# Hidden-layer ReLU split between the Scalar and Vector engines, and a new split of the last transposed-x1 evacuations

A Trainium2 kernel in raw Bass, reviewed for correctness before it was run.

## The reference

~~~python
import numpy as np
import jax
import jax.numpy as jnp
def _softmax(x, axis=-1):
    return jax.nn.softmax(x, axis=axis)
def _gelu(x):
    return jax.nn.gelu(x, approximate=True)
def _silu(x):
    return jax.nn.silu(x)
def _sigmoid(x):
    return jax.nn.sigmoid(x)
def _layernorm(x, axis=-1, eps=1e-05):
    m = jnp.mean(x, axis=axis, keepdims=True)
    v = jnp.var(x, axis=axis, keepdims=True)
    return (x - m) / jnp.sqrt(v + eps)
def _scatter_add(tgt, idx, src, axis=0):
    return tgt.at[idx].add(src)
def _segment_sum(src, seg, n):
    return jax.ops.segment_sum(src, seg, n)
kernel_name = 'mk_xattn_ffn_d1_seqx_r8_5f9640'
def setup_inputs(seed: int=0):
    np.random.seed(seed)
    _w = jnp.asarray
    def _rec_inputs():
        import jax
        import jax.numpy as jnp
        _rk = jax.random.key(seed)
        x = -0.000125 + 0.9999 * jax.random.normal(jax.random.fold_in(_rk, 1), (64, 128, 128), jnp.float32)
        _lenS = 128 - jax.random.randint(jax.random.fold_in(_rk, 7), (64,), 0, max(1, 128 // 4) + 1, jnp.int32)
        _lenS2 = 77 - jax.random.randint(jax.random.fold_in(_rk, 8), (64,), 0, max(1, 77 // 4) + 1, jnp.int32)
        _ctx_768P = jax.random.normal(jax.random.fold_in(_rk, 11), (64, 16, 96), jnp.float32)
        _ctx_768c = jax.random.dirichlet(jax.random.fold_in(_rk, 511), 0.3 * jnp.ones((16,), jnp.float32), (64, 77))
        _ctx_768t = jnp.einsum('bsk,bkd->bsd', _ctx_768c, _ctx_768P)
        _ctx_768t = _ctx_768t * jax.lax.rsqrt(jnp.mean(jnp.square(_ctx_768t)) + 1e-12) * 0.953939
        ctx_768 = -7.36909e-05 + 0.999899 * (_ctx_768t + 0.3 * jax.random.normal(jax.random.fold_in(_rk, 611), (64, 77, 96), jnp.float32))
        return (x, ctx_768)
    x, ctx_768 = _rec_inputs()
    def _L0_xattn_setup():
        import jax, jax.numpy as jnp
        import numpy as np
        import math
        E = 128
        EV = 128
        FFN = 512
        DINO = 96
        B, S, P = (64, 64, 32)
        def bitnet_linear(x, W, b):
            w_scale = jnp.maximum(jnp.mean(jnp.abs(W)), 1e-05)
            qW = jnp.sign(W) * (jnp.abs(W) > 0.5 * w_scale).astype(W.dtype)
            i_scale = jnp.maximum(jnp.max(jnp.abs(x)), 1e-08) / 127.0
            qx = jnp.clip(jnp.round(x / i_scale), -128.0, 127.0)
            out = jnp.einsum('...i,oi->...o', qx, qW) * (w_scale * i_scale)
            return out + b
        key = jax.random.key(seed)
        ks = iter(jax.random.split(key, 32))
        def lin_w(fin, fout):
            return jax.random.normal(next(ks), (fout, fin), jnp.float32) * math.sqrt(2.0 / fin)
        return {'text_embeddings': jax.random.normal(next(ks), (B, S, E), jnp.float32), 'dinov2_features': jax.random.normal(next(ks), (B, P, DINO), jnp.float32), 'W_d2v': lin_w(DINO, EV), 'b_d2v': jnp.zeros((EV,), jnp.float32), 'W_img': lin_w(EV, E), 'b_img': jnp.zeros((E,), jnp.float32), 'W_txt': lin_w(E, E), 'b_txt': jnp.zeros((E,), jnp.float32), 'W_att0': lin_w(E, E // 2), 'b_att0': jnp.zeros((E // 2,), jnp.float32), 'W_att1': lin_w(E, E // 2), 'b_att1': jnp.zeros((E // 2,), jnp.float32), 'W_f1': lin_w(2 * E, FFN), 'b_f1': jnp.zeros((FFN,), jnp.float32), 'W_f2': lin_w(FFN, E), 'b_f2': jnp.zeros((E,), jnp.float32)}
    _L0_xattn_all = _L0_xattn_setup()
    _L0_xattn_in = {k: v for k, v in _L0_xattn_all.items() if k in ('W_d2v', 'b_d2v', 'W_img', 'b_img', 'W_txt', 'b_txt', 'W_att0', 'b_att0', 'W_att1', 'b_att1', 'W_f1', 'b_f1', 'W_f2', 'b_f2')}
    del _L0_xattn_all
    def _L0_ffn_setup():
        import math
        import jax, jax.numpy as jnp
        import numpy as np
        D_MODEL = 128
        D_FF = 512
        N_EXPERTS = 8
        CAPACITY_FACTOR = 1.25
        L, B = (64, 8)
        def _route(tokens, router_w):
            T = tokens.shape[0]
            E = router_w.shape[0]
            capacity = int(math.ceil(T / E * CAPACITY_FACTOR))
            logits = tokens @ router_w.T
            probs = jax.nn.softmax(logits, axis=-1)
            top1_idx = jnp.argmax(probs, axis=-1)
            top1_prob = jnp.max(probs, axis=-1)
            order = jnp.lexsort((-top1_prob, top1_idx))
            sorted_e = top1_idx[order]
            counts = jnp.bincount(top1_idx, length=E)
            start = jnp.cumsum(counts) - counts
            pos_in_group = jnp.arange(T) - start[sorted_e]
            keep_sorted = pos_in_group < capacity
            keep = jnp.zeros((T,), bool).at[order].set(keep_sorted)
            return jnp.where(keep, top1_idx, 0).astype(jnp.int32)
        key = jax.random.key(seed)
        ks = jax.random.split(key, 6)
        s_in = 1.0 / math.sqrt(D_MODEL)
        s_ff = 1.0 / math.sqrt(D_FF)
        return {'x': jax.random.normal(ks[0], (L, B, D_MODEL), dtype=jnp.float32), 'router_w': jax.random.uniform(ks[1], (N_EXPERTS, D_MODEL), minval=-s_in, maxval=s_in), 'W1': jax.random.uniform(ks[2], (N_EXPERTS, D_MODEL, D_FF), minval=-s_in, maxval=s_in), 'b1': jax.random.uniform(ks[3], (N_EXPERTS, D_FF), minval=-s_in, maxval=s_in), 'W2': jax.random.uniform(ks[4], (N_EXPERTS, D_FF, D_MODEL), minval=-s_ff, maxval=s_ff), 'b2': jax.random.uniform(ks[5], (N_EXPERTS, D_MODEL), minval=-s_ff, maxval=s_ff)}
    _L0_ffn_all = _L0_ffn_setup()
    _L0_ffn_in = {k: v for k, v in _L0_ffn_all.items() if k in ('router_w', 'W1', 'b1', 'W2', 'b2')}
    del _L0_ffn_all
    return {'x': x, 'ctx_768': ctx_768, 'L0_xattn_W_d2v': _L0_xattn_in['W_d2v'], 'L0_xattn_b_d2v': _L0_xattn_in['b_d2v'], 'L0_xattn_W_img': _L0_xattn_in['W_img'], 'L0_xattn_b_img': _L0_xattn_in['b_img'], 'L0_xattn_W_txt': _L0_xattn_in['W_txt'], 'L0_xattn_b_txt': _L0_xattn_in['b_txt'], 'L0_xattn_W_att0': _L0_xattn_in['W_att0'], 'L0_xattn_b_att0': _L0_xattn_in['b_att0'], 'L0_xattn_W_att1': _L0_xattn_in['W_att1'], 'L0_xattn_b_att1': _L0_xattn_in['b_att1'], 'L0_xattn_W_f1': _L0_xattn_in['W_f1'], 'L0_xattn_b_f1': _L0_xattn_in['b_f1'], 'L0_xattn_W_f2': _L0_xattn_in['W_f2'], 'L0_xattn_b_f2': _L0_xattn_in['b_f2'], 'L0_ffn_router_w': _L0_ffn_in['router_w'], 'L0_ffn_W1': _L0_ffn_in['W1'], 'L0_ffn_b1': _L0_ffn_in['b1'], 'L0_ffn_W2': _L0_ffn_in['W2'], 'L0_ffn_b2': _L0_ffn_in['b2']}
def reference(x, ctx_768, L0_xattn_W_d2v, L0_xattn_b_d2v, L0_xattn_W_img, L0_xattn_b_img, L0_xattn_W_txt, L0_xattn_b_txt, L0_xattn_W_att0, L0_xattn_b_att0, L0_xattn_W_att1, L0_xattn_b_att1, L0_xattn_W_f1, L0_xattn_b_f1, L0_xattn_W_f2, L0_xattn_b_f2, L0_ffn_router_w, L0_ffn_W1, L0_ffn_b1, L0_ffn_W2, L0_ffn_b2):
    import jax
    import jax.numpy as jnp
    def _L0_xattn_ref(text_embeddings, dinov2_features, W_d2v, b_d2v, W_img, b_img, W_txt, b_txt, W_att0, b_att0, W_att1, b_att1, W_f1, b_f1, W_f2, b_f2):
        import jax, jax.numpy as jnp
        import numpy as np
        import math
        E = 128
        EV = 128
        FFN = 512
        DINO = 96
        B, S, P = (64, 64, 32)
        def bitnet_linear(x, W, b):
            w_scale = jnp.maximum(jnp.mean(jnp.abs(W)), 1e-05)
            qW = jnp.sign(W) * (jnp.abs(W) > 0.5 * w_scale).astype(W.dtype)
            i_scale = jnp.maximum(jnp.max(jnp.abs(x)), 1e-08) / 127.0
            qx = jnp.clip(jnp.round(x / i_scale), -128.0, 127.0)
            out = jnp.einsum('...i,oi->...o', qx, qW) * (w_scale * i_scale)
            return out + b
        b, s, e = text_embeddings.shape
        vis = bitnet_linear(dinov2_features, W_d2v, b_d2v)
        image_embeds = bitnet_linear(vis, W_img, b_img)
        fused = bitnet_linear(text_embeddings, W_txt, b_txt)
        inv_sqrt_e = 1.0 / math.sqrt(e)
        for Wa, ba in ((W_att0, b_att0), (W_att1, b_att1)):
            kv = bitnet_linear(image_embeds, Wa, ba)
            k = jnp.concatenate([kv, kv], axis=-1)
            scores = jnp.einsum('bse,bpe->bsp', fused, k) * inv_sqrt_e
            attn = jax.nn.softmax(scores, axis=-1)
            fused = fused + 0.1 * jnp.einsum('bsp,bpe->bse', attn, k)
        avg_img = jnp.mean(image_embeds, axis=1, keepdims=True)
        concatenated = jnp.concatenate([fused, jnp.broadcast_to(avg_img, (b, s, e))], axis=-1)
        h = jax.nn.relu(bitnet_linear(concatenated, W_f1, b_f1))
        return bitnet_linear(h, W_f2, b_f2)
    def _L0_ffn_ref(x, router_w, W1, b1, W2, b2):
        import math
        import jax, jax.numpy as jnp
        import numpy as np
        D_MODEL = 128
        D_FF = 512
        N_EXPERTS = 8
        CAPACITY_FACTOR = 1.25
        L, B = (64, 8)
        def _route(tokens, router_w):
            T = tokens.shape[0]
            E = router_w.shape[0]
            capacity = int(math.ceil(T / E * CAPACITY_FACTOR))
            logits = tokens @ router_w.T
            probs = jax.nn.softmax(logits, axis=-1)
            top1_idx = jnp.argmax(probs, axis=-1)
            top1_prob = jnp.max(probs, axis=-1)
            order = jnp.lexsort((-top1_prob, top1_idx))
            sorted_e = top1_idx[order]
            counts = jnp.bincount(top1_idx, length=E)
            start = jnp.cumsum(counts) - counts
            pos_in_group = jnp.arange(T) - start[sorted_e]
            keep_sorted = pos_in_group < capacity
            keep = jnp.zeros((T,), bool).at[order].set(keep_sorted)
            return jnp.where(keep, top1_idx, 0).astype(jnp.int32)
        Lx, Bx, D = x.shape
        T = Lx * Bx
        E = router_w.shape[0]
        tokens = x.reshape(T, D)
        final_e = _route(tokens, router_w)
        out = jnp.zeros_like(tokens)
        for e in range(E):
            h = jax.nn.relu(tokens @ W1[e] + b1[e])
            y = h @ W2[e] + b2[e]
            out = out + jnp.where((final_e == e)[:, None], y, 0.0)
        return out.reshape(Lx, Bx, D)
    x = x + _L0_xattn_ref(_layernorm(x, axis=-1), ctx_768, L0_xattn_W_d2v, L0_xattn_b_d2v, L0_xattn_W_img, L0_xattn_b_img, L0_xattn_W_txt, L0_xattn_b_txt, L0_xattn_W_att0, L0_xattn_b_att0, L0_xattn_W_att1, L0_xattn_b_att1, L0_xattn_W_f1, L0_xattn_b_f1, L0_xattn_W_f2, L0_xattn_b_f2)
    x = x + _L0_ffn_ref(_layernorm(x, axis=-1), L0_ffn_router_w, L0_ffn_W1, L0_ffn_b1, L0_ffn_W2, L0_ffn_b2)
    return x
_drawn_inputs = setup_inputs
def setup_inputs(seed=0):
    import zlib
    import numpy as np
    out = dict(_drawn_inputs(seed))
    spreads = {'L0_xattn_b_d2v': (0.0, 0.1),
     'L0_xattn_b_img': (0.0, 0.1),
     'L0_xattn_b_txt': (0.0, 0.1),
     'L0_xattn_b_att0': (0.0, 0.1),
     'L0_xattn_b_att1': (0.0, 0.269),
     'L0_xattn_b_f1': (0.0, 0.1),
     'L0_xattn_b_f2': (0.0, 0.1)}
    factors = {'L0_ffn_b1': 3.039}
    for name, (base, spread) in spreads.items():
        noise = np.random.default_rng([zlib.crc32(name.encode()), seed]).standard_normal(out[name].shape)
        drawn = base * np.exp(spread * noise) if base else spread * noise
        out[name] = jnp.asarray(drawn.astype(out[name].dtype))
    for name, factor in factors.items():
        out[name] = (out[name] * factor).astype(out[name].dtype)
    return out
~~~

## The kernel before

This version passed the check below.

Parts that the change does not touch are left out, as marked.

~~~python
from contextlib import ExitStack
import numpy as np
import concourse.bass as bass
from concourse import mybir
F32 = mybir.dt.float32
BF16 = mybir.dt.bfloat16
I32 = mybir.dt.int32
I16 = mybir.dt.int16
ALU = mybir.AluOpType
ACT = mybir.ActivationFunctionType
AX = mybir.AxisListType.X
P = 128
B = 64
S = 128
E = 128
CT = 77
DC = 96
KV = 64
FF = 512
NC = FF // P
NX = 8
T = B * S
GB = 4
G = B // GB
GT = GB * S
GC = GB * CT
CP = 112
CJ = B * CT // CP
CAP = int(np.ceil(T / NX * 1.25))
TILES = T // P
PASSES = TILES + NX - 1
RING = 32
TURNS = 8
DEPTH = 4
AHEAD = 7
WP = FF + NC + E
LAG = RING - 1
QUARTER = 4
HS = G // 2
SC = 16
NQ = CJ // 4
QC = 4 * CP
NP = 4
PC = B * CT // NP
XP = 8
OWN = (0, 3, 6)
AG = 5
GR = 4
XW = E + 2
MAGIC = 12582912.0
EPS = 1e-5
FULL = 2.0 ** 26
RADIX = (7, 7) + (5,) * 8
LEVELS = len(RADIX)
STEP = [4.0 * int(np.prod(RADIX[k + 1:])) for k in range(LEVELS)]
WAYS = max(RADIX)
FORMS = sorted(set(RADIX)) + [LEVELS]
EXP_IS_ONE = -2.0 ** -25
HT = 16
TIE = 1536.0
WIDTHS = (DC, E, E, E, E, NC * 2 * E, FF)
COUNTS = (E * DC, E * E, E * E, KV * E, KV * E, FF * 2 * E, E * FF)
D2V, IMG, TXT, ATT0, ATT1, F1, F2 = range(7)
NSMALL = 7 + NC + 3
Q_CTX, Q_VIS, Q_IMG, Q_X, Q_CAT, Q_H = range(6)
# ... lines 66 to 75 left out
class Chain:
    def __init__(self, eng, sem):
        self.eng, self.sem, self.base, self.count = eng, sem, 0, 0
    def link(self, ins):
        ins.then_inc(self.sem, 1)
        self.count += 1
    def join(self):
        self.eng.wait_ge(self.sem, self.base + self.count)
    def loop(self, start, end, per, body):
# ... lines 85 to 90 left out
def xattn_moe(nc, x, ctx_in, weights, biases, router_w, W1, b1, W2, b2, out):
    rows = nc.dram_tensor("token_rows", (T, XW), F32).ap()
    with ExitStack() as stack:
        def sb(name, shape, dtype=F32):
            return stack.enter_context(nc.sbuf_tensor(name, shape, dtype))
        def sem(name):
            return stack.enter_context(nc.semaphore(name))
        psum = stack.enter_context(nc.psum_tensor("psum", [P, 8, 512], F32))
# ... lines 99 to 245 left out
        s_wT = sem("weights_in_place")
        s_sc = sem("scales_ready")
        s_fs = sem("ctx_or_features_scaled")
        s_cq = sem("ctx_quantised")
# ... lines 250 to 291 left out
        s_hrm = sem("hidden_running_max_taken")
        s_relu = sem("relu_done")
        s_hq = sem("hidden_quantised")
        s_f2 = sem("out_product")
# ... lines 296 to 300 left out
        s_x2t = sem("x1_transposed")
        s_x2c = [sem(f"x1T_copied{n}") for n in range(2)]
        s_lt = sem("logits_ready")
        s_rw = sem("router_centred")
# ... lines 305 to 340 left out
        WOFF = [sum(WIDTHS[:k]) for k in range(7)]
        def wslice(t, k):
            return t[0:KV if k in (ATT0, ATT1) else P, WOFF[k]:WOFF[k] + WIDTHS[k]]
        def bank(n, width=512, rows_=P):
            return psum[0:rows_, n, 0:width]
        def bank_b(n):
            return psum[:, n, :].bitcast(BF16)
        def c4(i):
            return bass.ds(i * GC, GC)
        def g4(i):
            return bass.ds(i * GT, GT)
        def attention_steps(loop, step):
            for t in range(GR - 1):
                step(t, t, t)
            loop(1, G // GR, lambda r: [step(r * GR + (n - 1), (n - 1) % GR, G - 2) for n in range(GR)])
            for t in range(G - 1, G + 3):
                step(t, t % GR, t)
        def hidden_steps(loop, step):
            for t in range(-1, 5):
                step(t, t % 2, t)
            loop(0, (G - 6) // 2, lambda r: [step(r * 2 + (5 + n), (5 + n) % 2, G - 2) for n in range(2)])
            for t in range(G - 1, G + 4):
                step(t, t % 2, t)
        pieces = [(i, pair) for i in range(G) for pair in range(2)]
        def by_vector(k):
            return k % 8 == 3
        def vector_casts(k):
            return sum(by_vector(j) for j in range(k + 1))
        def wait_cast(eng, k):
            if by_vector(k):
                eng.wait_ge(s_hcd, vector_casts(k))
            else:
                eng.wait_ge(s_hcp, k + 1 - vector_casts(k))
        block = stack.enter_context(nc.Block())
        @block.sync
        def _(sp):
            ctx_rows = ctx_in.rearrange("b c d -> (b c) d").rearrange("(j p) d -> p j d", p=CP)
            ctx_tiles = ctx_raw[0:CP, :].rearrange("p (j d) -> p j d", j=CJ)
            w = CJ // NP
            for n in range(NP):
                sp.dma_start(ctx_tiles[:, w * n:w * n + w, :], ctx_rows[:, w * n:w * n + w, :]).then_inc(s_ctx[n], 16)
            for k in (D2V, IMG, TXT):
                sp.dma_start(bcol[:, k:k + 1], biases[k].rearrange("(p o) -> p o", o=1)).then_inc(s_small, 16)
            for l in range(2):
                for twice in range(2):
                    sp.dma_start(bcol[KV * twice:KV * twice + KV, ATT0 + l:ATT0 + l + 1],
                                 biases[ATT0 + l].rearrange("(p o) -> p o", o=1)).then_inc(s_small, 16)
            for c in range(NC):
                sp.dma_start(bcol[:, 5 + c:6 + c], biases[F1][P * c:P * c + P].rearrange("(p o) -> p o", o=1)
                             ).then_inc(s_small, 16)
            sp.dma_start(bf2[:, :], biases[F2].partition_broadcast(P)).then_inc(s_small, 16)
            sp.dma_start(small_w[0:NX, :], router_w).then_inc(s_small, 16)
            sp.dma_start(small_w[NX:, :], b1.rearrange("e (c p) -> (e c) p", p=P)).then_inc(s_small, 16)
            xt = x.rearrange("b s e -> s b e")
            w = B // XP
            for n in range(XP):
                sp.dma_start(xall[:, w * n:w * n + w, 0:E], xt[:, w * n:w * n + w, :]).then_inc(s_x[n], 16)
            for l in range(2):
                for v in ktok[l]:
                    sp.dma_start(v[CT:CT + 1, :].rearrange("p (a k) -> p a k", k=KV),
                                 biases[ATT0 + l].unsqueeze(0).unsqueeze(1).to_broadcast([1, 2 * GB, KV])
                                 ).then_inc(s_ktb, 16)
            rows_t = rows.rearrange("(t p) w -> p t w", p=P)
            for k in range(B // SC):
                if k == B // SC - 1:
                    sp.wait_ge(s_relu, NC * HS)
                    sp.dma_start(w1b[:, :, 0:FF], W1.rearrange("e d f -> d e f")).then_inc(s_moe, 16)
                sp.wait_ge(s_rs, k + 1)
                sp.dma_start(rows_t[:, SC * k:SC * k + SC, :], xall[:, SC * k:SC * k + SC, :]).then_inc(s_rows, 16)
            for e in range(NX):
                sp.dma_start(w2s[:, e, :, :], W2[e].rearrange("(c p) d -> p c d", p=P)).then_inc(s_moe, 16)
            sp.dma_start(w1b[:, :, FF + NC:WP], b2.rearrange("e d -> (e d)").partition_broadcast(P).rearrange(
                "p (e d) -> p e d", e=NX)).then_inc(s_moe, 16)
            sp.wait_ge(s_rows, 16 * (B // SC))
            sp.wait_ge(s_moe, 16 * 10)
            sp.wait_ge(s_seg, 4)
            sp.wait_ge(s_idx, 1)
            for a in range(PASSES):
                e = sp.value_load(expert_of[0:1, a:a + 1], min_val=0, max_val=NX - 1)
                wait(sp, s_yt, a - (AHEAD - 1))
                sp.dma_start(w_now[a % AHEAD], w1b[:, bass.ds(e, 1), :].rearrange("p e f -> p (e f)")
                             ).then_inc(s_wd[a % AHEAD], 16)
        @block.gpsimd
        def _(pool):
            pool.memset(ident[:, :], 0.0).then_inc(s_cc, 1)
            pool.memset(ident_b[:, :], 0.0).then_inc(s_cc, 1)
            pool.memset(not_before_b[:, :], 0.0).then_inc(s_cc, 1)
            pool.memset(same_expert[:, :], 0.0).then_inc(s_cc, 1)
            pool.memset(seg[:, :], 1.0).then_inc(s_cc, 1)
            pool.memset(ones[:, :], 1.0).then_inc(s_const, 1)
            pool.memset(ones_b[:, :], 1.0).then_inc(s_const, 1)
            pool.memset(magic[:, :], MAGIC).then_inc(s_const, 1)
            pool.memset(wsum[:, :], 0.0).then_inc(s_const, 1)
# ... lines 434 to 466 left out
            pool.wait_ge(s_mmc, 2 * NQ + 2)
            v = feat[:, :].rearrange("p (b a c) -> p b a c", b=B, a=CT // 11)
            so_far = qb_f[:, 4 * GC:4 * GC + B * 11].rearrange("p (b c) -> p b c", b=B)
            parts = [v[:, :, a, :] for a in range(CT // 11)] + [so_far[:, :, c] for c in range(1, 11)]
            for n, new in enumerate(parts[1:]):
                wide = n + 2 <= CT // 11
                dst, old = (so_far, so_far if n else parts[0]) if wide else (
                    avg[:, :], avg[:, :] if n + 2 > CT // 11 + 1 else so_far[:, :, 0])
                pool.tensor_tensor(dst, old, new, ALU.add).then_inc(s_avg, 1)
                pool.wait_ge(s_avg, n + 1)
# ... lines 477 to 496 left out
            attention_steps(lambda a, b, body: for_loop(pool, a, b, body), step)
            pool.wait_ge(s_hq, HS)
            pool.iota(row_no_b, pattern=[[1, P], [0, HT]], base=0, channel_multiplier=0,
                      allow_small_or_imprecise_dtypes=True).then_inc(s_look, 1)
            def by_expert(ap):
                return ap.rearrange("p (t e) -> p t e", e=NX)
            def sum_own(v, first, dst):
                pool.wait_ge(s_look, first)
# ... lines 505 to 552 left out
        def _(act):
            def linear(src_bank, dst, k, b):
                return act.activation(dst, src_bank, ACT.Identity, bias=bcol[:, b:b + 1], scale=scale[:, k:k + 1])
            for k in range(5):
                act.dma_start(wslice(wraw, k), weights[k]).then_inc(s_w, 16)
# ... lines 558 to 570 left out
            act.wait_ge(s_wtr, 1)
            act.copy(wT[0:DC, 0:P], bank_b(0)[0:DC, 0:P]).then_inc(s_wT, 1)
            act.copy(wT[:, P:3 * P], bank_b(0)[:, P:3 * P]).then_inc(s_wT, 1)
            act.copy(attT[:, :, :, :], bank_b(0)[:, 3 * P:4 * P].rearrange("p (l k) -> p l k", l=2)
                     .unsqueeze(2).to_broadcast([P, 2, 2, KV])).then_inc(s_wT, 1)
            for k in range(NQ):
                act.wait_ge(s_tr, k + 1)
                act.copy(qa[0:DC, QC * k:QC * k + QC], bank_b(3 + k % 2)[0:DC, 0:QC]).then_inc(s_trc, 1)
            def linears(first, k):
                for n in range(NQ):
                    act.wait_ge(s_mm, first + n + 1)
                    linear(bank(5 + (first + n) % 2, QC), feat[:, QC * n:QC * n + QC], k, k).then_inc(s_mmc, 1)
            act.wait_ge(s_small, 16 * NSMALL)
            act.wait_ge(s_sc, 1)
            linears(0, D2V)
            act.wait_ge(s_wtr, 2)
            act.copy(f1T[:, :, :], bank_b(1).rearrange("p (h f) -> p h f", h=2)).then_inc(s_wT, 1)
            act.wait_ge(s_wtr, 3)
            act.copy(f2T[:, :, :], bank_b(2)[:, 0:FF].rearrange("p (c d) -> p c d", c=NC)).then_inc(s_wT, 1)
            act.wait_ge(s_wtr, 4)
            act.copy(small_wT[:, :], bank(7, NX + NX * NC)).then_inc(s_wT, 1)
            act.copy(rw_cols[:, :], psum[:, 7, 0:NX]).then_inc(s_rw, 1)
            act.wait_ge(s_var, 1)
            act.activation(tmp[:, 3, :], tmp[:, 2, :], ACT.Sqrt).then_inc(s_std, 1)
# ... lines 595 to 603 left out
            for n in range(NP):
                scale_up(scaled[:, PC * n:PC * n + PC], feat[:, PC * n:PC * n + PC], Q_VIS, s_fs)
            act.wait_ge(s_sc, 2)
            linears(NQ, IMG)
            for n in range(3, AG):
                normalise(n)
            act.wait_ge(s_inv, Q_IMG + 1)
            for n in range(NP):
                scale_up(scaled[:, PC * n:PC * n + PC], feat[:, PC * n:PC * n + PC], Q_IMG, s_fs)
            def scale_tokens(k, done):
                act.wait_ge(s_inv, k + 1)
                w = T // XP
                for n in range(XP):
                    if n not in OWN:
                        scale_up(big[:, w * n:w * n + w], big[:, w * n:w * n + w], k, done)
            act.activation(warm[:, :], magic[0:1, :], ACT.Exp, scale=0.0)
            scale_tokens(Q_X, s_xs)
            w = T // XP
            for n in range(XP // 2):
                act.wait_ge(s_tr, NQ + n + 1)
                act.copy(xqT[:, w * n:w * n + w], bank_b(n)).then_inc(s_trc, 1)
            act.sem_inc(s_pt[0], 1)
            act.sem_inc(s_pt[1], 1)
# ... lines 627 to 634 left out
            def key_tokens(i, n):
                act.wait_ge(s_kt, i + 1)
                for l in range(2):
                    wait(act, s_av[l], i - (GR - 2) if l else i)
                    v = bank(7, GB * P, CT).rearrange("p (b l k) -> p b l k", b=GB, l=2)[:, :, l:l + 1, :]
                    m = act.activation(ktok[l][n % (GR if l else 2)][0:CT, :].rearrange("p (b a k) -> p b a k", b=GB, a=2),
                                       v.to_broadcast([CT, GB, 2, KV]), ACT.Copy,
                                       scale=scale[0:CT, ATT0 + l:ATT0 + l + 1])
# ... lines 643 to 647 left out
            def probs_out(l, i):
                act.wait_ge(s_t[l], i + 2)
                act.wait_ge(s_av[l], i + 1)
                act.copy(probT[l][0:CT, :], bank(3 + l, 512, CT)).then_inc(s_pt[l], 1)
            def step(t, n, last):
                if 1 <= last < G + 1:
                    probs_out(0, t - 1)
                if last < G:
                    exp(0, t, n)
                if 3 <= last:
                    probs_out(1, t - 3)
                if 2 <= last < G + 2:
                    exp(1, t - 2, n + 2)
                if last < G - 1:
                    operands(t + 1, n + 1)
                if last < G:
                    key_tokens(t, n)
            act.wait_ge(s_sc, 4)
            act.wait_ge(s_p1, 2)
            operands(0, 0)
            attention_steps(lambda a, b, body: for_loop(act, a, b, body), step)
            scale_tokens(Q_CAT, s_cs)
            for k, (i, pair) in enumerate(pieces):
                if not by_vector(k):
                    act.wait_ge(s_h, k + 1)
                    first = 4 * (i % 2) + 2 * pair
                    act.copy(hint[pair][:, i, :, :], psum[:, first:first + 2, :]).then_inc(s_hcp, 1)
            act.wait_ge(s_sc, 6)
            def relu(h, c):
                products = hint[c // 2][:, 2 * h:2 * h + 2, c % 2, :]
                act.activation(u[h % 2][:, c, :].rearrange("p (g n) -> p g n", g=2), products, ACT.Relu,
                               bias=h_bias[:, c:c + 1], scale=h_scale[:, :]).then_inc(s_relu, 1)
            def sqrt2(k):
                act.wait_ge(s_var2, k + 1)
                act.activation(tmp[:, 3, 0:SC], tmp[:, 2, 0:SC], ACT.Sqrt).then_inc(s_std2, 1)
            def x1T_out(i):
                act.wait_ge(s_x2t, i + 1)
                wait(act, s_lt, i - 1)
                act.copy(xsT[0], bank(2)).then_inc(s_x2c[0], 1)
            for h in range(-1, HS + 1):
                if h + 1 < HS:
                    wait(act, s_hq, h)
                    relu(h + 1, 0)
                    relu(h + 1, 1)
                if h >= 1:
                    x1T_out(2 * h - 2)
                    if h % 2 == 1 and h >= 3:
                        sqrt2((h - 3) // 2)
                if h + 1 < HS:
                    relu(h + 1, 2)
                    relu(h + 1, 3)
            sqrt2(B // SC - 1)
            act.wait_ge(s_d, 1)
            act.activation(route(4), route(0), ACT.Exp).then_inc(s_ex, 1)
            act.wait_ge(s_v, 1)
            act.copy(mine_b, route(1)).then_inc(s_rs_act, 1)
            act.wait_ge(s_vt, 2)
            for k in range(LEVELS):
                if k:
                    act.wait_ge(s_cand, k)
                for j in range(RADIX[k] // 2, RADIX[k] - 1):
                    m = act.activation(route(5 + j), bank(3), ACT.Sign, bias=cand[:, j:j + 1], scale=-1.0,
                                       accum_out=cnt[:, j:j + 1])
                m.then_inc(s_cnt_act, 1)
            act.wait_ge(s_rs_pe, 2)
            act.copy(route(3), bank(5)).then_inc(s_rs_act, 1)
            act.activation(tie_ones_b[:, :], ones_b[:, :], ACT.Copy, scale=TIE).then_inc(s_rs_act, 1)
            act.activation(tie_not_before_b[:, :], not_before_b[:, :], ACT.Copy, scale=TIE).then_inc(s_rs_act, 1)
            act.wait_ge(s_rs_pe, 3)
            act.copy(above8[:, :], bank(2, NX)).then_inc(s_rs_act, 1)
            for i in range(B // HT):
                act.wait_ge(s_ht, i + 1)
                act.activation(hot_tile[:, i * HT:(i + 1) * HT, 0, :], hot[:, i * HT:(i + 1) * HT, :], ACT.Copy,
                               scale=part_no[:, :])
                for q in range(i * HT, (i + 1) * HT, QUARTER):
                    m = act.activation(hot_tile[:, q:q + QUARTER, 1, :], hot[:, q:q + QUARTER, :], ACT.Copy,
                                       scale=float(q // QUARTER))
                m.then_inc(s_hp, 1)
            def gathered_out(a):
                act.wait_ge(s_gt, a + 1)
                wait(act, s_l1, a - (DEPTH - 1))
                act.copy(gT[a % DEPTH], bank(a % 2, P)).then_inc(s_gc, 1)
            def begin_result(t):
                act.wait_ge(s_g[t % TURNS], 16 * (t // TURNS + 1))
                if t >= RING:
                    act.wait_ge(s_o[t % TURNS], 16 * ((t - RING) // TURNS + 1))
                act.copy(yring[:, t % RING, :], xring[:, t % RING, 0:E]).then_inc(s_yx, 1)
            def hidden_out(a):
                act.wait_ge(s_l1, a + 1)
# ... lines 737 to 750 left out
        def _(pe):
# ... lines 752 to 790 left out
            def linears(first, w, src, pieces=None):
                for n in range(NQ):
                    pe.wait_ge(s_mmc, first + n + 1)
                    if pieces is not None:
                        pe.wait_ge(pieces, (QC * n + QC - 1) // PC + 1)
                    pe.matmul(bank(5 + (first + n) % 2, QC), w, src[:, QC * n:QC * n + QC],
# ... lines 797 to 827 left out
            def keys_product(l, i):
                wait(pe, s_sub[l], i + 1 if l == 0 else i - 1)
                wait(pe, s_k[l], i)
                pe.matmul(bank(1 + l, GC), attT[:, l, :, :].rearrange("p a k -> p (a k)"), qa[:, c4(i)],
# ... lines 832 to 840 left out
            def scores(l, i, n, keys_read):
                pe.wait_ge(s_f if l == 0 else s_up[0], i + 1 + l)
                pe.wait_ge(s_k[l], keys_read)
                src = fused1 if l else fused0
# ... lines 845 to 928 left out
            def turn_x1(i):
                pe.wait_ge(s_x1, i + 1)
                wait(pe, s_x2c[i % 2], i // 2)
                for b in range(GB):
                    m = pe.transpose(bank(2 + i % 2)[:, P * b:P * b + P], xall[:, i * GB + b, 0:E], ident[:, :])
                m.then_inc(s_x2t, 1)
            def logits(i):
                pe.wait_ge(s_x2c[i % 2], i // 2 + 1)
                for b in range(GB):
                    t = i * GB + b
# ... lines 939 to 1045 left out
        def _(dve):
# ... lines 1047 to 1050 left out
            def global_scale(k, uses, meanwhile=(None, None)):
                if meanwhile[0]:
                    meanwhile[0]()
                dve.wait_ge(s_grow, k + 1)
                dve.tensor_reduce(gmax[0:1, k:k + 1], psum[0:1, 7, 0:P], AX, ALU.max).then_inc(s_gm, 1)
                if meanwhile[1]:
                    meanwhile[1]()
# ... lines 1058 to 1061 left out
                for w in uses:
                    ins = dve.tensor_tensor(scale[:, w:w + 1], ws[:, w:w + 1], iscale[:, k:k + 1], ALU.mult)
                    if w == uses[-1]:
                        ins.then_inc(s_sc, 1)
            def layer_norm_steps(st, mean, n, ready, count, done):
                me, m2e, mo, m2o = (st[:, :, j] for j in (1, 2, 4, 5))
# ... lines 1068 to 1090 left out
            ch.join()
            dve.tensor_reduce(amax[0:CP, Q_CTX:Q_CTX + 1], part[0:CP, 0, 0:NP], AX, ALU.max).then_inc(s_amax, 1)
            def weight_sums(which):
                dve.wait_ge(s_w, 16 * 7)
# ... lines 1095 to 1108 left out
            dve.tensor_tensor(scale[:, D2V:D2V + 1], ws[:, D2V:D2V + 1], iscale[:, Q_CTX:Q_CTX + 1], ALU.mult
                              ).then_inc(s_sc, 1)
            ch.link(dve.tensor_scalar(wlim[:, 0, :], ws[:, :], 0.5, None, ALU.mult))
            do(dve.tensor_scalar(wlim[:, 1, :], ws[:, :], -0.5, None, ALU.mult))
# ... lines 1113 to 1165 left out
            maxima(0, range(1, NP))
            dve.tensor_reduce(amax[:, Q_VIS:Q_VIS + 1], part[:, 0, 0:NP], AX, ALU.max).then_inc(s_amax, 1)
            global_scale(Q_VIS, [IMG], (lambda: less_mean(AG), lambda: less_mean(AG + 1)))
            less_mean(AG + 2)
            ch.join()
            take_magic_off(qb, NP, s_vq, [lambda n=n: over_deviation(n) for n in range(AG, XP)])
            ch.join()
            def ln_max(n, lo, hi):
                ch.link(dve.tensor_reduce(part[:, 1, n:n + 1], big[:, lo * T // XP:hi * T // XP], AX, ALU.max,
                                          apply_absolute_value=True))
            ln_max(0, AG, XP)
            maxima(NQ)
            dve.tensor_reduce(amax[:, Q_IMG:Q_IMG + 1], part[:, 0, 0:NP], AX, ALU.max).then_inc(s_amax, 1)
            dve.wait_ge(s_xn, 3)
            global_scale(Q_IMG, [ATT0, ATT1], (None, lambda: ln_max(1, 0, 2)))
            ln_max(2, 2, 3)
            dve.wait_ge(s_xn, AG)
            ln_max(3, 3, AG)
            ch.join()
            dve.tensor_reduce(amax[:, Q_X:Q_X + 1], part[:, 1, 0:NP], AX, ALU.max).then_inc(s_amax, 1)
            global_scale(Q_X, [TXT], (lambda: take_magic_off(qa, 2 * NP, s_iq), None))
            def quantise_tokens(k, scaled_, done):
                w, waits = T // XP, 0
                for n in range(XP):
                    v = big[:, w * n:w * n + w]
                    if n in OWN:
                        dve.wait_ge(s_inv, k + 1)
                        do(dve.tensor_scalar(v, v, inv[:, k:k + 1], MAGIC, ALU.mult, ALU.add))
                    else:
                        waits += 1
                        dve.wait_ge(scaled_, waits)
# ... lines 1197 to 1205 left out
            def scores_in(l):
                return bank(1 + l, GC).rearrange("p (b c) -> p b c", b=GB)
            def maximum(l, i):
                dve.wait_ge(s_smm[l], i + 1)
                dve.tensor_reduce(amx[:, l, :], scores_in(l), AX, ALU.max).then_inc(s_mx[l], 1)
            def less_max(l, i, n):
                dve.wait_ge(s_mx[l], i + 1)
# ... lines 1213 to 1222 left out
            def update(l, i, n):
                dve.wait_ge(s_av[l], i + 2)
                dst, src = (big[:, g4(i)], fused1[n % GR]) if l else (fused1[n % GR], fused0[n % GR])
                dve.scalar_tensor_tensor(dst, bank(5 + l), 0.1, src, ALU.mult, ALU.add).then_inc(s_up[l], 1)
            def maximum_fused(i):
                dve.wait_ge(s_up[1], i + 2)
                dve.tensor_reduce(part[:, 2, bass.ds(i, 1)], big[:, g4(i)], AX, ALU.max,
                                  apply_absolute_value=True).then_inc(s_fm, 1)
            def step(t, n, last):
# ... lines 1232 to 1255 left out
            do(dve.tensor_scalar(avg[:, :], avg[:, :], 1.0 / CT, None, ALU.mult))
            ch.link(dve.tensor_reduce(part[:, 3, 0:1], avg[:, :], AX, ALU.max, apply_absolute_value=True))
            dve.wait_ge(s_fm, G)
            ch.join()
            do(dve.tensor_reduce(part[:, 3, 1:2], part[:, 2, 0:G], AX, ALU.max))
            dve.tensor_tensor(amax[:, Q_CAT:Q_CAT + 1], part[:, 3, 0:1], part[:, 3, 1:2], ALU.max).then_inc(s_amax, 1)
            global_scale(Q_CAT, [F1])
            dve.wait_ge(s_inv, Q_CAT + 1)
            do(dve.tensor_scalar(avg[:, :], avg[:, :], inv[:, Q_CAT:Q_CAT + 1], MAGIC, ALU.mult, ALU.add))
            dve.tensor_scalar(avg_q[:, :], avg[:, :], MAGIC, None, ALU.subtract).then_inc(s_catq, 1)
            quantise_tokens(Q_CAT, s_cs, s_catq)
            for k, (i, pair) in enumerate(pieces):
                if by_vector(k):
                    dve.wait_ge(s_h, k + 1)
                    first = 4 * (i % 2) + 2 * pair
                    dve.tensor_copy(hint[pair][:, i, :, :], psum[:, first:first + 2, :]).then_inc(s_hcd, 1)
                wait_cast(dve, k)
                dve.wait_ge(s_hrm, k + 1)
                dve.tensor_tensor(hrun[pair], hrun[pair], hint[pair][:, i, :, :], ALU.max).then_inc(s_hrm, 1)
            dve.wait_ge(s_hrm, 2 * G + 2)
            both = feat[:, 0:2 * GT].bitcast(I16).rearrange("p (c n) -> p c n", c=NC)
            do(dve.tensor_tensor(both[:, :, 0:GT // 2], both[:, :, 0:GT // 2], both[:, :, GT // 2:GT], ALU.max))
            do(dve.tensor_reduce(part[:, 0, 0:NC], both[:, :, 0:GT // 2], AX, ALU.max))
            do(dve.scalar_tensor_tensor(part[:, 1, 0:NC], part[:, 0, 0:NC], scale[:, F1:F1 + 1], bcol[:, 5:5 + NC],
                                        ALU.mult, ALU.add))
            do(dve.tensor_scalar(part[:, 1, 0:NC], part[:, 1, 0:NC], 0.0, None, ALU.max))
            dve.tensor_reduce(amax[:, Q_H:Q_H + 1], part[:, 1, 0:NC], AX, ALU.max).then_inc(s_amax, 1)
            dve.wait_ge(s_grow, Q_H + 1)
            dve.tensor_reduce(gmax[0:1, Q_H:Q_H + 1], psum[0:1, 7, 0:P], AX, ALU.max).then_inc(s_gm, 1)
            dve.wait_ge(s_gcol, Q_H + 1)
            do(dve.tensor_scalar(iscale[:, Q_H:Q_H + 1], psum[:, 7, P + Q_H:P + Q_H + 1], 1e-8, 1.0 / 127.0,
                                 ALU.max, ALU.mult))
            do(dve.reciprocal(inv[:, Q_H:Q_H + 1], iscale[:, Q_H:Q_H + 1]))
            ch.link(dve.tensor_tensor(scale[:, F2:F2 + 1], ws[:, F2:F2 + 1], iscale[:, Q_H:Q_H + 1], ALU.mult))
            ch.link(dve.tensor_scalar(h_bias[:, :], bcol[:, 5:5 + NC], inv[:, Q_H:Q_H + 1], None, ALU.mult))
            ch.join()
            dve.tensor_tensor(h_scale[:, :], scale[:, F1:F1 + 1], inv[:, Q_H:Q_H + 1], ALU.mult).then_inc(s_sc, 1)
            def quantise_hidden(h):
                wait(dve, s_f2, 2 * h - 2)
                for c in range(0, NC, 1 if h == 0 else NC):
                    cs = slice(c, c + 1 if h == 0 else NC)
                    dve.wait_ge(s_relu, h * NC + cs.stop)
                    m = dve.tensor_copy(hq[h % 2][:, cs, :], u[h % 2][:, cs, :])
                m.then_inc(s_hq, 1)
            def x1(i):
                xr = xall[:, i * GB:(i + 1) * GB, 0:E]
                dve.wait_ge(s_f2, i + 1)
                dve.scalar_tensor_tensor(xr, bank(i % 2).rearrange("p (b d) -> p b d", b=GB), scale[:, F2:F2 + 1],
                                         xr, ALU.mult, ALU.add).then_inc(s_x1, 1)
            small = []
            def half_statistics(i):
                dve.wait_ge(s_x1, i + 1)
                for b in range(GB):
                    if i == G - 1 and b == GB // 2:
                        x1T_out(i)
                    if small:
                        small.pop(0)()
                    m = dve.bn_stats(stats[:, i * GB + b, :], xall[:, i * GB + b, 0:E])
                m.then_inc(s_bn, 1)
            def x1T_out(i):
                dve.wait_ge(s_x2t, i + 1)
                wait(dve, s_lt, i - 1)
                dve.tensor_copy(xsT[1], bank(3)).then_inc(s_x2c[1], 1)
            def statistics(k):
                t = slice(k * SC, (k + 1) * SC)
                return layer_norm_steps(stats[:, t, :], xall[:, t, E], SC, s_bn, (k + 1) * (SC // GB), s_var2)
            def inverse_deviation(k):
                dve.wait_ge(s_std2, k + 1)
                dve.wait_ge(s_mean, k + 2)
                dve.reciprocal(xall[:, k * SC:(k + 1) * SC, E + 1], tmp[:, 3, 0:SC]).then_inc(s_rs, 1)
            dve.wait_ge(s_res, G)
            for h in range(HS + 1):
                if h < HS:
                    quantise_hidden(h)
                for i in (2 * h - 1, 2 * h):
                    if 0 <= i < G:
                        x1(i)
                    if 1 <= i <= G:
                        half_statistics(i - 1)
                        if i % 2 == 0 and i < G:
                            x1T_out(i - 1)
                        if i % (SC // GB) == 0:
                            small.extend(statistics(i // (SC // GB) - 1))
                        elif i % (SC // GB) == 2 and i > SC // GB:
                            inverse_deviation(i // (SC // GB) - 1)
            for piece in small:
                piece()
            def v3(ap):
                return ap.rearrange("p (t e) -> p t e", e=NX)
            def over_e(ap):
                return ap.unsqueeze(2).to_broadcast([P, B, NX])
            def over_t(ap):
                return ap.unsqueeze(1).to_broadcast([P, B, NX])
            dve.wait_ge(s_lt, G)
            do(dve.tensor_reduce(t64[1][:, :], v3(bank(4)), AX, ALU.max))
            do(dve.tensor_tensor(v3(route(0)), v3(bank(4)), over_e(t64[1][:, :]), ALU.subtract))
            inverse_deviation(B // SC - 1)
            dve.wait_ge(s_rs, B // SC)
            dve.tensor_tensor(v3(route(0)), v3(route(0)), over_e(xall[:, :, E + 1]), ALU.mult).then_inc(s_d, 1)
            dve.wait_ge(s_d, 1)
            do(dve.scalar_tensor_tensor(v3(route(1)), v3(route(0)), EXP_IS_ONE, over_t(rank8[:, :]), ALU.is_ge, ALU.mult))
            do(dve.tensor_reduce(t64[2][:, :], v3(route(1)), AX, ALU.max))
            ch.link(dve.tensor_tensor(v3(route(1)), v3(route(1)), over_e(t64[2][:, :]), ALU.is_equal))
            ch.link(dve.memset(thr[:, :], 0.0))
            ch.link(dve.tensor_scalar(cand[:, :], nth[:, :], -STEP[0], None, ALU.mult))
            dve.wait_ge(s_ex, 1)
            ch.link(dve.tensor_copy(w1b[:, :, FF:FF + NC], b1col))
            do(dve.tensor_reduce(t64[1][:, :], v3(route(4)), AX, ALU.add))
            do(dve.tensor_scalar(t64[1][:, :], t64[1][:, :], 1.0, None, ALU.max))
            top = t64[3][:, :]
            do(dve.reciprocal(top, t64[1][:, :]))
# ... lines 1367 to 1370 left out
            def count(column, limit, form):
                return dve.tensor_scalar(route(5 + column).bitcast(I16)[:, 0:512], key, limit, None, form, ALU.add,
                                         accum_out=cnt[:, column:column + 1])
            first, start, end = spans[:, 0, :], spans[:, 1, :], spans[:, 2, :]
            spread = bank(7, 4 * PASSES).rearrange("p (k a) -> p k a", a=PASSES)
            def pass_tables(k):
# ... lines 1377 to 1385 left out
                elif k == 2:
                    do(dve.tensor_tensor_scan(dropped_to, ones[:, 0:NX], dropped, 0.0, ALU.mult, ALU.add))
                    ch.link(dve.tensor_scalar(end, kept_to, dropped_to[:, NX - 1:NX], None, ALU.add))
                    ch.link(dve.tensor_scalar(start[:, 1:NX], kept_to[:, 0:NX - 1], dropped_to[:, NX - 1:NX], None,
                                              ALU.add))
                    ch.join()
                    dve.scalar_tensor_tensor(drop8[:, :], dropped_to, kept[:, 0:1], dropped, ALU.add, ALU.subtract
                                             ).then_inc(s_seg, 1)
                elif k == 3:
                    dve.wait_ge(s_seg, 1)
                    ch.link(dve.tensor_scalar(lowest, start, 0.5 - P / 2, 1.0 / P, ALU.add, ALU.mult))
                    ch.link(dve.tensor_scalar(highest, end, P / 2 - 0.5, 1.0 / P, ALU.add, ALU.mult))
                    ch.join()
                    ch.link(dve.tensor_scalar(lowest, lowest, MAGIC, MAGIC, ALU.add, ALU.subtract))
                    do(dve.tensor_scalar(highest, highest, MAGIC, MAGIC, ALU.add, ALU.subtract))
# ... lines 1401 to 1424 left out
            def level(k):
# ... lines 1426 to 1429 left out
                if k + 1 < LEVELS:
                    more = RADIX[k + 1] - 1
                    ch.join()
                    do(dve.tensor_scalar(base[:, 0:more], nth[:, 0:more], -STEP[k + 1], thr[:, :], ALU.mult, ALU.add))
                pass_tables(k)
# ... lines 1435 to 1437 left out
                if k + 1 < LEVELS:
# ... lines 1439 to 1441 left out
                    dve.wait_ge(s_cand, k + 1)
                else:
                    do(dve.scalar_tensor_tensor(thr[:, :], met[:, :], -w, thr[:, :], ALU.mult, ALU.add))
            for k in range(LEVELS):
# ... lines 1446 to 1561 left out
_WEIGHTS = ["d2v", "img", "txt", "att0", "att1", "f1", "f2"]
def kernel(**inputs):
# ... lines 1564 to 1567 left out
    def given(name):
        a = np.ascontiguousarray(inputs[name])
        arrays[f"in_{name}"] = a
        return nc.dram_tensor(f"in_{name}", a.shape, mybir.dt.from_np(a.dtype), kind="ExternalInput").ap()
# ... lines 1572 to 1574 left out
    out = nc.dram_tensor("out_0", (B, S, E), F32, kind="ExternalOutput").ap()
# ... lines 1576 to 1579 left out
~~~

## The change

The start of the second feed-forward product waits on the Scalar engine, which alone computes every ReLU block of the quantised hidden layer. The change moves three early blocks, (0,3), (1,3) and (1,2), to the Vector engine. There each is computed as max(scale·product, −bias) + bias through an fp32 scratch in an idle part of `feat`. In exchange, the last two odd `x1T_out` copies (13 and 15) go to the Scalar engine, which has no ReLU work left by then, and the Vector engine is freed for the closing statistics. Waits on `s_relu` are recomputed with `relus(h, c)`.

~~~diff
--- before.py
+++ after.py
@@ -370,8 +370,13 @@
             if by_vector(k):
                 eng.wait_ge(s_hcd, vector_casts(k))
             else:
                 eng.wait_ge(s_hcp, k + 1 - vector_casts(k))
+        vector_relus = [(0, 3), (1, 3), (1, 2)]
+        def relus(h, c):
+            return sum((a, b) not in vector_relus for a in range(h + 1) for b in range(NC if a < h else c + 1))
+        relu_raw = feat[:, 2 * GT:4 * GT]
+        h_floor = sb("h_floor", [P, NC])
         block = stack.enter_context(nc.Block())
         @block.sync
         def _(sp):
             ctx_rows = ctx_in.rearrange("b c d -> (b c) d").rearrange("(j p) d -> p j d", p=CP)
@@ -402,9 +407,9 @@
                                  ).then_inc(s_ktb, 16)
             rows_t = rows.rearrange("(t p) w -> p t w", p=P)
             for k in range(B // SC):
                 if k == B // SC - 1:
-                    sp.wait_ge(s_relu, NC * HS)
+                    sp.wait_ge(s_relu, relus(HS - 1, NC - 1))
                     sp.dma_start(w1b[:, :, 0:FF], W1.rearrange("e d f -> d e f")).then_inc(s_moe, 16)
                 sp.wait_ge(s_rs, k + 1)
                 sp.dma_start(rows_t[:, SC * k:SC * k + SC, :], xall[:, SC * k:SC * k + SC, :]).then_inc(s_rows, 16)
             for e in range(NX):
@@ -673,8 +678,10 @@
                     first = 4 * (i % 2) + 2 * pair
                     act.copy(hint[pair][:, i, :, :], psum[:, first:first + 2, :]).then_inc(s_hcp, 1)
             act.wait_ge(s_sc, 6)
             def relu(h, c):
+                if (h, c) in vector_relus:
+                    return
                 products = hint[c // 2][:, 2 * h:2 * h + 2, c % 2, :]
                 act.activation(u[h % 2][:, c, :].rearrange("p (g n) -> p g n", g=2), products, ACT.Relu,
                                bias=h_bias[:, c:c + 1], scale=h_scale[:, :]).then_inc(s_relu, 1)
             def sqrt2(k):
@@ -682,21 +689,24 @@
                 act.activation(tmp[:, 3, 0:SC], tmp[:, 2, 0:SC], ACT.Sqrt).then_inc(s_std2, 1)
             def x1T_out(i):
                 act.wait_ge(s_x2t, i + 1)
                 wait(act, s_lt, i - 1)
-                act.copy(xsT[0], bank(2)).then_inc(s_x2c[0], 1)
+                act.copy(xsT[i % 2], bank(2 + i % 2)).then_inc(s_x2c[i % 2], 1)
             for h in range(-1, HS + 1):
                 if h + 1 < HS:
                     wait(act, s_hq, h)
                     relu(h + 1, 0)
                     relu(h + 1, 1)
+                if h == HS:
+                    x1T_out(2 * h - 3)
                 if h >= 1:
                     x1T_out(2 * h - 2)
                     if h % 2 == 1 and h >= 3:
                         sqrt2((h - 3) // 2)
                 if h + 1 < HS:
                     relu(h + 1, 2)
                     relu(h + 1, 3)
+            x1T_out(G - 1)
             sqrt2(B // SC - 1)
             act.wait_ge(s_d, 1)
             act.activation(route(4), route(0), ACT.Exp).then_inc(s_ex, 1)
             act.wait_ge(s_v, 1)
@@ -1289,15 +1299,30 @@
             ch.link(dve.tensor_tensor(scale[:, F2:F2 + 1], ws[:, F2:F2 + 1], iscale[:, Q_H:Q_H + 1], ALU.mult))
             ch.link(dve.tensor_scalar(h_bias[:, :], bcol[:, 5:5 + NC], inv[:, Q_H:Q_H + 1], None, ALU.mult))
             ch.join()
             dve.tensor_tensor(h_scale[:, :], scale[:, F1:F1 + 1], inv[:, Q_H:Q_H + 1], ALU.mult).then_inc(s_sc, 1)
+            def relu(h, c):
+                products = hint[c // 2][:, 2 * h:2 * h + 2, c % 2, :]
+                do(dve.tensor_scalar(relu_raw.rearrange("p (g n) -> p g n", g=2), products, h_scale[:, :],
+                                     h_floor[:, c:c + 1], ALU.mult, ALU.max))
+                ch.link(dve.tensor_scalar(u[h % 2][:, c, :], relu_raw, h_bias[:, c:c + 1], None, ALU.add))
             def quantise_hidden(h):
                 wait(dve, s_f2, 2 * h - 2)
+                if h == 0:
+                    dve.wait_ge(s_sc, 6)
+                    do(dve.tensor_scalar(h_floor[:, :], h_bias[:, :], -1.0, None, ALU.mult))
+                    relu(0, 3)
                 for c in range(0, NC, 1 if h == 0 else NC):
                     cs = slice(c, c + 1 if h == 0 else NC)
-                    dve.wait_ge(s_relu, h * NC + cs.stop)
+                    dve.wait_ge(s_relu, relus(h, cs.stop - 1))
+                    if h < 2 and cs.stop == NC:
+                        ch.join()
                     m = dve.tensor_copy(hq[h % 2][:, cs, :], u[h % 2][:, cs, :])
+                    if h == 0 and c == 0:
+                        relu(1, 3)
                 m.then_inc(s_hq, 1)
+                if h == 0:
+                    relu(1, 2)
             def x1(i):
                 xr = xall[:, i * GB:(i + 1) * GB, 0:E]
                 dve.wait_ge(s_f2, i + 1)
                 dve.scalar_tensor_tensor(xr, bank(i % 2).rearrange("p (b d) -> p b d", b=GB), scale[:, F2:F2 + 1],
@@ -1305,10 +1330,8 @@
             small = []
             def half_statistics(i):
                 dve.wait_ge(s_x1, i + 1)
                 for b in range(GB):
-                    if i == G - 1 and b == GB // 2:
-                        x1T_out(i)
                     if small:
                         small.pop(0)()
                     m = dve.bn_stats(stats[:, i * GB + b, :], xall[:, i * GB + b, 0:E])
                 m.then_inc(s_bn, 1)
@@ -1331,9 +1354,9 @@
                     if 0 <= i < G:
                         x1(i)
                     if 1 <= i <= G:
                         half_statistics(i - 1)
-                        if i % 2 == 0 and i < G:
+                        if i % 2 == 0 and i < G - 2:
                             x1T_out(i - 1)
                         if i % (SC // GB) == 0:
                             small.extend(statistics(i // (SC // GB) - 1))
                         elif i % (SC // GB) == 2 and i > SC // GB:
~~~

## The check

The check is the build for the chip, then a run in the instruction-level simulator with its race detector on. The run must end, and the outputs must be finite and agree with the reference within bounds. The ways it can end:

A. it passes
B. a data race: two accesses to the same memory (SBUF, PSUM or DRAM) that nothing orders, a PSUM bank conflict among them
C. a semaphore race: a wait that different increments can meet, or an increment or clear that is not ordered with a wait and can change what the wait sees
D. deadlock or hang: instructions wait on each other for ever, whether the build finds the cycle, the simulator stops, or the run times out
E. NaN or inf turns up in an output or on the way
F. wrong values: finite, but they differ from the reference by more than the check allows
G. a read of memory that was never written or still holds another tile's data, or an access out of bounds
H. the build refuses the kernel: no space, an operand or instruction that the hardware rules do not allow, or a check of the builder such as low-precision accumulation
I. the chip stops the program with an error

## The review, before the run

**`s_relu` counts.** Only the Scalar engine increments it, skipping the three moved blocks. `relus(0, c)` gives 1, 2, 3, 3; `relus(1, 3)` is 5; `relus(2, 3)` is 9; `relus(7, 3)` is 3 + 2 + 24 = 29. The Scalar engine issues blocks in (h, c) order, so each value names the intended block. The SP wait is now 29, which is reachable. A wait for 32 in code not shown would hang; none is visible.

**SP overwriting `hint` with W1.** The three Vector reads of `hint` no longer count in `s_relu`. However, the Scalar engine issues relu(7, ·) only after `wait(act, s_hq, h)` with h = 6. `s_hq` passes 2 only after the `ch.join()` in `quantise_hidden(1)`. The reads are therefore ordered before the DMA.

**`u` buffers.**
- Vector writes u[0] slice 3 and u[1] slices 3 and 2; Scalar writes the other slices.
- RAW into the `hq` copy is closed by `if h < 2 and cs.stop == NC: ch.join()`, which runs before the c = 3 copy at h = 0 and before the single copy at h = 1.
- Reuse by relu(2, ·) and relu(3, ·) waits for `s_hq` 1 and 2, each incremented by a copy issued after that join.

**Inputs of the Vector ReLU.** `h_scale` is covered by `dve.wait_ge(s_sc, 6)`, and `h_bias` by the `ch.join()` before `h_scale`. `h_floor` is written inside `do`. `hint` is covered by `wait_cast(dve, k)` over all pieces.

**`relu_raw`.**
- `feat[:, 1024:2048]` lies above the running maxima in `feat[:, 0:2 * GT]` and inside 64·77 = 4928 columns.
- Earlier users (features, the Pool sums) finished before the Q_CAT scale.
- Within a block, the first operation is in `do`, so the second reads settled data.
- Between relu(0,3) and relu(1,3) there is a same-engine WAR: the linked add reads `relu_raw`, and after one copy the next multiply writes it with no join between. The Vector engine is an in-order queue and the writer starts after the reader, so this should be accepted. relu(1,2) follows the join at c = 3.
- The definitions of `u`, `hq` and `hint` are not shown. By size, a pair of 16-bit `hq` or `u` buffers needs 4096 fp32 columns and only 3904 remain above the maxima, so aliasing is unlikely.

**`x1T_out` coverage.** Vector now does 1, 3, …, 11 (`i < G - 2`). Scalar does evens 0 to 14 as 2h−2, 13 at h = 8, and 15 after the loop. Each index is done exactly once.

**`s_x2c[1]` has two incrementing engines.** Vector gives 1 to 6, Scalar 7 and 8. Scalar's copy of 13 waits for `s_x2t` ≥ 14, and `turn_x1(13)` itself waited for `s_x2c[1]` ≥ 6. It also waits for `s_lt` ≥ 12, so logits(11), the last reader of xsT[1] and the other waiter on 6, has finished. Copy 15 waits for `s_lt` ≥ 14 in the same way. No wait can be met by the wrong increment. Bank 3 and xsT[1] are ordered by the same chain.

**Deadlock at the tail.**
- Scalar reaches copy 13 after copy 12 and `sqrt2(2)`.
- `sqrt2(2)` needs `s_var2` = 3, produced by pieces popped in half_statistics(12).
- Those run before the place where Vector formerly did copy 13, so no new dependence on PE appears.
- Copies 14 and 15 need logits(12) and logits(13), which precede them.
- `sqrt2(3)` comes after copy 15, and the Vector engine needs it only after `s_lt` reaches 16.

**Numerics.** max(s·p, −b) + b equals relu(s·p + b) for finite values, with one extra fp32 rounding of about 1e-5 on values up to 127. The clamped branch gives exactly 0. `u` must be an integer type, since nothing else rounds here, so the Vector store has to round as the Scalar store does.

**Build.** Shapes match: [P, 2, 512] against 1024 columns. Both pointer scalars are fp32, and `h_floor` adds 16 bytes per partition.

**Least trust:** `relu_raw`, for the unjoined reuse between relu(0,3) and relu(1,3) and for aliasing in the definitions not shown. Next is the Vector engine's rounding into `u`.

A 0.71, B 0.10, C 0.03, D 0.04, E 0.01, F 0.06, G 0.02, H 0.02, I 0.01

Forecast: A.

## The result

The version failed with a data race.

~~~text
RaceCondition: Single-core race (core 0)
WRITE(feat) without proper synchronization with prior op READ(feat) which is DVE instruction #418, but this WRITE is only synchronized with DVE instructions through #417.
Prior Instruction I-9768 : DVE TensorScalarPtr wait:S[vector_chain]>=65 out=[dt.int16@tok_b_set+3072:[[8192, 128], [1, 1024]]] in=[dt.float32@feat_set+1024:[[4928, 128], [1, 1024]], dt.float32@h_bias_set+3:[[4, 128], [1, 1]]] op0=AluOpType.add reverse0=False op1=AluOpType.bypass reverse1=False apply_transpose=False is_tensor_scalar_addr=False is_scalar_tensor_tensor=False is_tensor_tensor_scan=False negate_second_output=False  update:S[vector_chain]++1
Current Instruction I-9771 : DVE TensorScalarPtr out=[dt.float32@feat_set+1024:[[4928, 128], [1, 1024]]] in=[dt.int16@big_set+2560:[[16384, 128], [1024, 2], [1, 512]], dt.float32@h_scale_set:[[1, 128], [1, 1]], dt.float32@h_floor_set+3:[[4, 128], [1, 1]]] op0=AluOpType.mult reverse0=False op1=AluOpType.max reverse1=False apply_transpose=False is_tensor_scalar_addr=False is_scalar_tensor_tensor=False is_tensor_tensor_scan=False negate_second_output=False  update:S[vector_chain]++1
~~~

## The repair

A later version passed the same check. Against the failing version:

~~~diff
--- before.py
+++ after.py
@@ -368,19 +368,19 @@
             return sum(by_vector(j) for j in range(k + 1))
         def wait_cast(eng, k):
             if by_vector(k):
                 eng.wait_ge(s_hcd, vector_casts(k))
             else:
                 eng.wait_ge(s_hcp, k + 1 - vector_casts(k))
         vector_relus = [(0, 3), (1, 3), (1, 2)]
         def relus(h, c):
             return sum((a, b) not in vector_relus for a in range(h + 1) for b in range(NC if a < h else c + 1))
-        relu_raw = feat[:, 2 * GT:4 * GT]
+        relu_raw = {piece: feat[:, (n + 1) * 2 * GT:(n + 2) * 2 * GT] for n, piece in enumerate(vector_relus)}
         h_floor = sb("h_floor", [P, NC])
         block = stack.enter_context(nc.Block())
         @block.sync
         def _(sp):
             ctx_rows = ctx_in.rearrange("b c d -> (b c) d").rearrange("(j p) d -> p j d", p=CP)
             ctx_tiles = ctx_raw[0:CP, :].rearrange("p (j d) -> p j d", j=CJ)
             w = CJ // NP
             for n in range(NP):
                 sp.dma_start(ctx_tiles[:, w * n:w * n + w, :], ctx_rows[:, w * n:w * n + w, :]).then_inc(s_ctx[n], 16)
@@ -1296,21 +1296,21 @@
             do(dve.tensor_scalar(iscale[:, Q_H:Q_H + 1], psum[:, 7, P + Q_H:P + Q_H + 1], 1e-8, 1.0 / 127.0,
                                  ALU.max, ALU.mult))
             do(dve.reciprocal(inv[:, Q_H:Q_H + 1], iscale[:, Q_H:Q_H + 1]))
             ch.link(dve.tensor_tensor(scale[:, F2:F2 + 1], ws[:, F2:F2 + 1], iscale[:, Q_H:Q_H + 1], ALU.mult))
             ch.link(dve.tensor_scalar(h_bias[:, :], bcol[:, 5:5 + NC], inv[:, Q_H:Q_H + 1], None, ALU.mult))
             ch.join()
             dve.tensor_tensor(h_scale[:, :], scale[:, F1:F1 + 1], inv[:, Q_H:Q_H + 1], ALU.mult).then_inc(s_sc, 1)
             def relu(h, c):
                 products = hint[c // 2][:, 2 * h:2 * h + 2, c % 2, :]
-                do(dve.tensor_scalar(relu_raw.rearrange("p (g n) -> p g n", g=2), products, h_scale[:, :],
+                do(dve.tensor_scalar(relu_raw[h, c].rearrange("p (g n) -> p g n", g=2), products, h_scale[:, :],
                                      h_floor[:, c:c + 1], ALU.mult, ALU.max))
-                ch.link(dve.tensor_scalar(u[h % 2][:, c, :], relu_raw, h_bias[:, c:c + 1], None, ALU.add))
+                ch.link(dve.tensor_scalar(u[h % 2][:, c, :], relu_raw[h, c], h_bias[:, c:c + 1], None, ALU.add))
             def quantise_hidden(h):
                 wait(dve, s_f2, 2 * h - 2)
                 if h == 0:
                     dve.wait_ge(s_sc, 6)
                     do(dve.tensor_scalar(h_floor[:, :], h_bias[:, :], -1.0, None, ALU.mult))
                     relu(0, 3)
                 for c in range(0, NC, 1 if h == 0 else NC):
                     cs = slice(c, c + 1 if h == 0 else NC)
                     dve.wait_ge(s_relu, relus(h, cs.stop - 1))
~~~

## Which parts matter

Each of these was run through the same check:

- only the part of the repair at lines 1305 to 1307 (from `do(dve.tensor_scalar(relu_raw.rearrange("p (g n) -> p g n", g=2), prod`) of the failing version: was refused by the build ("ValueError: Input dims and shape must have the same length. input_dims = [["p"], ["g", "n"]], input_shape = [] /   line 1055, in xattn_moe: @block.vector /   line 1352, in _: quantise_hidden(h)")

## Why

The fault is the single scratch `relu_raw = feat[:, 2 * GT:4 * GT]`, shared by all three Vector blocks, together with the unjoined `ch.link` that ends each block.

The two instructions can be identified by their addresses.

- **Prior, I-9768.** It reads `feat_set+1024` and `h_bias_set+3` and writes `tok_b_set+3072`. Since 3072 = 3·1024, the output is slice c = 3. This is the closing add of relu(0,3), `ch.link(dve.tensor_scalar(u[h % 2][:, c, :], relu_raw, ...))`.
- **Current, I-9771.** It writes `feat_set+1024` and reads `big_set+2560`. In `hint[c // 2][:, 2 * h:2 * h + 2, c % 2, :]` that offset is 2·1024 + 512, so h = 1 and c % 2 = 1. With `h_floor_set+3` this is the multiply of relu(1,3).

The order of issue in `quantise_hidden(0)` is as follows.

1. The relu(0,3) multiply writes `relu_raw` inside `do`. I-9768 then carries `wait:S[vector_chain]>=65`, which fits a join after that multiply.
2. The relu(0,3) add reads `relu_raw`. It is only linked: it increments the chain and nothing waits for it yet.
3. At c = 0 the engine waits for `s_relu` ≥ 1 and runs the copy into `hq`. `if h < 2 and cs.stop == NC` is false, so there is no join. The Scalar engine's block (0,0) does not depend on the add, so the `s_relu` wait does not cover it.
4. The relu(1,3) multiply overwrites `relu_raw`.

Nothing that the Vector engine has waited for by step 4 covers the add. That is the message: the write is "only synchronized with DVE instructions through #417", and the read is #418. The join in the `do` around the relu(1,3) multiply would cover the add, but it comes after that multiply has been issued.

The other reuse is ordered. relu(1,2) follows the c = 3 join, and that join covers relu(1,3)'s linked add.

The repair makes `relu_raw` a dictionary. Its pieces start at columns 1024, 2048 and 3072 and end at 4096, within the 4928 columns of `feat` and above the maxima in `feat[:, 0:2 * GT]`. Each piece is written once and read once by these blocks, and the read follows the join in `do`. The write-after-read no longer exists, so this cures the fault and does not hide it.

The other two changed lines, in `relu`, only select the piece by `[h, c]`. The run with lines 1305 to 1307 alone was refused by the build. There `relu_raw` is still an access pattern, and `relu_raw[h, c]` picks one element, hence `input_shape = []`. That run shows that the use lines need the new definition. It says nothing more about the race. The definition line alone was not run; a dictionary has no `rearrange`, so it should not build.

By the order above, two pieces would do, since relu(1,2) could reuse either earlier one after the c = 3 join (not run). A `ch.join()` before the relu(1,3) multiply with the single scratch should also satisfy the checker (not run). It would make the Vector engine wait for its own add.

The definitions of `do` and of `u` are not printed. That `do` joins is inferred from the wait on I-9768 and from the message.

## On a chip

Probably only the checker objects here: the Trainium skill (page VectorE: DVE Perf Modes) measures stale data for a same-engine read after a write and finds one intervening Vector operation enough to remove it, and here the `hq` copy stands between the read and the overwrite. That page measures no write-after-read between two instructions, so harmlessness on a chip is an inference and not shown.

## The review in hindsight

The review found the exact place and chose another letter. It described the reuse between relu(0,3) and relu(1,3) "with no join between" and named it as least trusted. It then closed the doubt with "The Vector engine is an in-order queue and the writer starts after the reader, so this should be accepted."

That step assumed, without checking, that issue order on one engine counts as ordering for the race detector. Issue order says when the write may start. The check asks whether the earlier read is known to be complete.

The code pointed the other way. It separates `ch.link`, which only counts an instruction, from `ch.join`, which waits for it. It pays for joins between operations of this one engine throughout, as in the `ch.join()` between the two writes of `lowest` in `pass_tables`. The review used that distinction correctly for `u`, where it relied on a join between the linked add and the `hq` copy. The same question about `relu_raw` shows that the first join after the relu(0,3) add follows the relu(1,3) multiply.

The review also cleared relu(1,2) by its join at c = 3. Needing a join there and none at c = 0 was the inconsistency to follow. The second doubt, aliasing with storage not shown, played no part.

## What to carry to other kernels

When a scratch buffer is shared by successive calls of a helper, check the last read of one call against the first write of the next, even if both run on one engine. In a hand-synchronised kernel the race detector refused such a write-after-read, although another instruction stood between the two. An increment without a wait orders nothing, and a wait placed after the overwriting instruction comes too late. Either wait for that read before the reuse (not run here) or give each call its own region, as the passing version does, and check that region's earlier users in the same way.
